# A change to a kernel

A Trainium2 kernel in raw Bass. Each change is traced through the code before it is run; then its result is given, and at the end why.

## The inputs

From the reference program:

~~~python
kernel_name = 'mk_flamingo_gated_d1_seqx_r8_bae4a1'
~~~

The reference program's inputs, by name, type and shape:

~~~text
x: float32 [8, 128, 256]
ctx_2048: float32 [8, 128, 256]
g_xattn: float32 [1]
g_ffn: float32 [1]
L0_xattn_ssm_kernel: float32 [16, 256]
L0_xattn_D: float32 [16]
L0_ffn_w_gate: float32 [1024, 256]
L0_ffn_w_up: float32 [1024, 256]
L0_ffn_w_down: float32 [256, 1024]
~~~

## The kernel

This version passes the check below.

~~~python
from contextlib import ExitStack
import concourse.bass as bass
from concourse import mybir
ALU = mybir.AluOpType
ACT = mybir.ActivationFunctionType
F32 = mybir.dt.float32
BF16 = mybir.dt.bfloat16
AX_X = mybir.AxisListType.X
LN_EPS = 1e-5
Q_EPS = 1e-5
ROUND = 12582912.0
P = 128
HD = 8
HB = HD // 2
PAIRS = 3 * HB * HB
GH = 4
def gated_block(nc, x, ctx_in, g_xattn, g_ffn, filt, D, w_gate, w_up, w_down, out):
    B, S, L = x.shape
    H = filt.shape[0]
    F = w_gate.shape[0]
    NH = 2
    BH = B // NH
    NP = B // 2
    LB = L // P
    KT = L // P
    FT = F // P
    NG = H // GH
    ROWS = LB * BH
    SLOTS = HD
    ACC = SLOTS // 4
    FW = 512
    NF = F // FW
    assert S == P and L == 2 * P and B == 8 and H * HD == P and F == 2 * FW
    with ExitStack() as ctx:
        def sb(name, shape, dt=F32):
            return ctx.enter_context(nc.sbuf_tensor(name, shape, dt))
        def ps(name, shape):
            return ctx.enter_context(nc.psum_tensor(name, shape, F32))
        def sem(name):
            return ctx.enter_context(nc.semaphore(name))
        x_sb = sb("x_sb", [P, B, L])
        ident = sb("ident", [P, P])
        flip = sb("flip", [P, P])
        identb = sb("identb", [P, P], BF16)
        skip = sb("skip", [H, 1])
        toep = sb("toep", [P, H, L])
        kT = sb("kT", [P, NH, NG, ROWS, GH, HD])
        qT = sb("qT", [P, NH, ROWS, H, HD])
        kk = sb("kk", [P, NH, NG, ROWS, GH, PAIRS])
        prod = sb("prod", [P, NH, SLOTS, ROWS, P])
        late = prod[:, 1].rearrange("p s r n -> p (s r n)")
        WN = F * L // P
        xn = late[:, WN:2 * WN].rearrange("p (b l) -> p b l", b=B)
        ctx_sb = sb("ctx_sb", [P, B, L])
        wint = [kT[:, 0].rearrange("p g r h i -> p (g r h i)").bitcast(BF16), sb("wint1", [P, WN], BF16)[:],
                sb("wint2", [P, WN], BF16)[:]]
        wgT = sb("wgT", [P, KT, F], BF16)
        wuT = sb("wuT", [P, KT, F], BF16)
        wdT = sb("wdT", [P, FT, L], BF16)
        x1 = ctx_sb
        ones = sb("ones", [P, P])
        free = kk[:, 0].rearrange("p g r h c -> p (g r h c)")
        ln2 = free[:, 0:B * L].rearrange("p (b l) -> p b l", b=B)
        xq = free[:, B * L:B * L * 3 // 2].bitcast(BF16).rearrange("p (b l) -> p b l", b=B)
        xqT = free[:, B * L * 3 // 2:2 * B * L].bitcast(BF16).rearrange("p (b k t) -> p b k t", b=B, k=KT)
        sig = sb("sig", [P, 2, FW])
        ffn = sb("ffn", [P, 2 * WN])
        hid = [ffn[:, 0:F], ffn[:, F:2 * F], free[:, 2 * B * L:2 * B * L + F], free[:, 2 * B * L + F:2 * B * L + 2 * F]]
        hq = ffn[:, 2 * F:3 * F].bitcast(BF16).rearrange("p (n f) -> p n f", n=2)
        hqT = ffn[:, 3 * F:4 * F].bitcast(BF16).rearrange("p (n f t) -> p n f t", n=2, t=P)
        wraw = [late[:, 0:WN], ffn[:, 0:WN], ffn[:, WN:2 * WN]]
        sigf = sig[:].rearrange("p n c -> p (n c)")
        filt_sb = sigf[0:H, 0:L]
        taps = sigf[0:H, L:2 * L + P]
        junk = sigf.bitcast(BF16)
        y_sb = x_sb
        gains = sb("gains", [P, 2])
        tg = sb("tg", [P, 2])
        warm = sb("warm", [P, 1])
        stats = sb("stats", [P, B, 6])
        mv = sb("mv", [P, B, 2])
        rstd = sb("rstd", [P, B])
        veps = sb("veps", [P, B])
        neghalf = sb("neghalf", [P, B])
        stats2 = sb("stats2", [P, B, 6])
        mv2 = sb("mv2", [P, B, 2])
        rstd2 = sb("rstd2", [P, B])
        veps2 = sb("veps2", [P, B])
        wabs = sb("wabs", [P, 3])
        wscale = sb("wscale", [P, 3])
        winv = sb("winv", [P, 3])
        dscale = sb("dscale", [P, 1])
        roundc = sb("roundc", [P, 1])
        unround = sb("unround", [P, 1])
        amax = sb("amax", [P, B])
        xs = sb("xs", [P, B])
        xinv = sb("xinv", [P, B])
        xrec = sb("xrec", [P, B])
        gs = sb("gs", [P, B])
        us = sb("us", [P, B])
        hm = sb("hm", [P, B])
        hs = sb("hs", [P, B])
        xam = sb("xam", [P, B])
        hrec = sb("hrec", [P, B])
        hinv = sb("hinv", [P, B])
        os_ = sb("os_", [P, B])
        taps_dram = nc.dram_tensor("taps_dram", (H, P + L), F32, kind="Internal").ap()
        conv = ps("conv", [P, 3, 512])
        gate = ps("gate", [P, 512])
        up = ps("up", [P, 2, 512])
        tr = ps("tr", [P, 512])
        acc = ps("acc", [P, 512])
        early = [gate[:], up[:, 0, :], up[:, 1, :], acc[:]]
        trb = tr[:].bitcast(BF16)
        turned = [b.bitcast(BF16) for b in early[0:3]]
        s_ctx = [sem(f"ctx_loaded{i}") for i in range(NH)]
        s_x = [sem(f"x_loaded{i}") for i in range(NH)]
        s_taps = sem("taps_loaded")
        s_skip = sem("skip_loaded")
        s_tapsz = sem("taps_cleared")
        s_tapsd = sem("taps_added")
        s_tapsw = sem("taps_written")
        s_toep = [sem(f"toep_loaded{i}") for i in range(NG)]
        s_g = sem("gains_loaded")
        s_w = [sem(f"w_loaded{i}") for i in range(3)]
        s_const = sem("constants_set")
        s_ident = sem("ident_set")
        s_tg = sem("tanh_done")
        s_st = sem("ln1_stats")
        s_mv = sem("ln1_meanvar")
        s_rs = sem("ln1_rstd")
        s_vp = sem("ln1_veps")
        s_xn = sem("ln1_done")
        s_early = sem("early_transposed")
        s_earlyc = sem("early_copied")
        s_kk0 = sem("first_pairs_formed")
        s_kk = sem("pairs_formed")
        s_conv = sem("head_convolved")
        s_prod = sem("head_products")
        s_add1 = sem("addends_halved_once")
        s_add = sem("addends_halved")
        s_wabs = sem("w_abs_summed")
        s_wsum = sem("w_abs_total")
        s_wsc = sem("w_scales")
        s_dsc = sem("down_scale")
        s_wround = sem("w_rounded")
        s_wT = sem("w_turned")
        s_wTc = sem("w_turned_copied")
        s_wint = sem("w_integers")
        s_mix = sem("pair_mixed")
        s_x1 = sem("residual_done")
        s_mv2 = sem("ln2_meanvar")
        s_ln2 = sem("x_scale_chain")
        s_gs = sem("gate_scale_done")
        s_vp2 = sem("ln2_veps")
        s_rs2 = sem("ln2_rstd")
        s_xq = sem("x_quantised")
        s_xqp = sem("xq_transposed")
        s_xqT = sem("xq_copied")
        s_gate = sem("gate_done")
        s_up = sem("up_done")
        s_sig = sem("sigmoid_done")
        s_hid = sem("hidden_done")
        s_hch = sem("hidden_scale_chain")
        s_os = sem("out_scale_done")
        s_hr = sem("hidden_rounded")
        s_hq = sem("hidden_quantised")
        s_hp = sem("hidden_transposed")
        s_hT = sem("hidden_copied")
        s_y = sem("ffn_done")
        s_fin = sem("final_done")
        s_out = sem("out_stored")
        block = ctx.enter_context(nc.Block())
        WSUM_AT = {0: 3, 1: 7, 2: 10}
        TURN_W_AT = {0: 0, 1: 1, 2: 2}
        MIX_AT = 3
        QX_AT = 5
        XQ_AT = 7
        GU_AT = {0: 8, 1: 10, 2: 12, 3: 14}
        DOWN_AT = {0: 12, 1: 14}
        @block.sync
        def _(sp):
            def load_half(dst, src, s, done):
                sp.dma_start(dst[:, s * BH:(s + 1) * BH, :],
                             src[s * BH:(s + 1) * BH].rearrange("b p l -> p b l")).then_inc(done, 16)
            sp.dma_start(filt_sb, filt).then_inc(s_taps, 16)
            load_half(ctx_sb, ctx_in, 0, s_ctx[0])
            load_half(x_sb, x, 0, s_x[0])
            sp.wait_ge(s_tapsd, 2)
            sp.dma_start(taps_dram, taps).then_inc(s_tapsw, 16)
            load_half(ctx_sb, ctx_in, 1, s_ctx[1])
            sp.wait_ge(s_tapsw, 16)
            for g in range(NG):
                sp.dma_start(toep[:, g * GH:(g + 1) * GH], bass.AP(
                    taps_dram.tensor, g * GH * (P + L), [[1, P], [P + L, GH], [1, L]])).then_inc(s_toep[g], 16)
                if g == 0:
                    load_half(x_sb, x, 1, s_x[1])
            for i, w in enumerate((w_gate, w_up, w_down)):
                sp.dma_start(wraw[i].rearrange("p (t d) -> p t d", d=w.shape[1]),
                             w.rearrange("(t p) d -> p t d", p=P)).then_inc(s_w[i], 16)
            for t in range(B):
                sp.wait_ge(s_fin, t + 1)
                sp.dma_start(out[t], y_sb[:, t, :]).then_inc(s_out, 16)
            sp.wait_ge(s_out, 16 * B)
        def hidden_bank(t):
            return (tr[:] if t < BH or t % 2 == 0 else conv[:, 0, :]).bitcast(BF16)
        def out_bank(t):
            return (acc[:] if t < BH or t % 2 == 0 else conv[:, 1, :])[:, 0:L]
        def mix_bank(p):
            return (acc[:], tr[:], conv[:, 0, :], conv[:, 1, :])[p]
        def form_pairs(eng, s, g):
            kg = kT[:, s, g].rearrange("p r h i -> p (r h) i")
            og = kk[:, s, g].rearrange("p r h c -> p (r h) c")
            n = ROWS * GH
            for blk, i0, j0 in ((0, 0, 0), (1, HB, HB), (2, 0, HB)):
                o = og[:, :, blk * HB * HB:(blk + 1) * HB * HB].rearrange("p n (i j) -> p n i j", i=HB)
                a = kg[:, :, i0:i0 + HB].unsqueeze(3).to_broadcast([P, n, HB, HB])
                b = kg[:, :, j0:j0 + HB].unsqueeze(2).to_broadcast([P, n, HB, HB])
                last = eng.tensor_tensor(o, a, b, ALU.mult)
            return last
        @block.gpsimd
        def _(pool):
            pool.dma_start(skip[:], D.unsqueeze(1)).then_inc(s_skip, 16)
            pool.dma_start(gains[:, 0:1], g_xattn.unsqueeze(0).to_broadcast([P, 1])).then_inc(s_g, 16)
            pool.dma_start(gains[:, 1:2], g_ffn.unsqueeze(0).to_broadcast([P, 1])).then_inc(s_g, 16)
            nc.gpsimd.memset(ident[:], 0.0).then_inc(s_const, 1)
            nc.gpsimd.memset(identb[:], 0.0).then_inc(s_const, 1)
            nc.gpsimd.memset(flip[:], 0.0).then_inc(s_const, 1)
            pool.wait_ge(s_const, 3)
            nc.gpsimd.affine_select(out=ident[:], in_=ident[:], compare_op=ALU.not_equal, fill=1.0,
                                    base=0, pattern=[[-1, P]], channel_multiplier=1).then_inc(s_ident, 1)
            nc.gpsimd.affine_select(out=identb[:], in_=identb[:], compare_op=ALU.not_equal, fill=1.0,
                                    base=0, pattern=[[-1, P]], channel_multiplier=1).then_inc(s_ident, 1)
            nc.gpsimd.affine_select(out=flip[:], in_=flip[:], compare_op=ALU.not_equal, fill=1.0,
                                    base=1 - P, pattern=[[1, P]], channel_multiplier=1).then_inc(s_ident, 1)
            nc.gpsimd.memset(neghalf[:], -0.5).then_inc(s_const, 1)
            nc.gpsimd.memset(ones[:], 1.0).then_inc(s_const, 1)
            pool.wait_ge(s_const, 5)
            def rstd_of_half(s):
                pool.wait_ge(s_vp, s + 1)
                half = slice(s * BH, (s + 1) * BH)
                nc.gpsimd.tensor_tensor(rstd[:, half], veps[:, half], neghalf[:, half], ALU.pow).then_inc(s_rs, 1)
            def pairs(s, g):
                form_pairs(nc.gpsimd, s, g).then_inc(s_kk, 1)
            halved = [0]
            def halve(s, h0, n=GH):
                pool.wait_ge(s_prod, s * H + h0 + n)
                c = slice(h0 * HD, (h0 + n) * HD)
                lo = prod[:, s, 0:4, :, c].rearrange("p s r (h a j) -> p (s r) h a j", a=2, j=HB)
                hi = prod[:, s, 4:8, :, c].rearrange("p s r (h a j) -> p (s r) h a j", a=2, j=HB)
                for a in range(2):
                    nc.gpsimd.tensor_tensor(lo[:, :, :, a], lo[:, :, :, a], hi[:, :, :, 1 - a], ALU.add).then_inc(s_add1, 1)
                halved[0] += 1
                pool.wait_ge(s_add1, 2 * halved[0])
                nc.gpsimd.tensor_tensor(prod[:, s, 0:2, :, c], prod[:, s, 0:2, :, c], prod[:, s, 2:4, :, c],
                                        ALU.add).then_inc(s_add, 1)
            def rstd_of(n, b0, nb):
                pool.wait_ge(s_vp2, n + 1)
                nc.gpsimd.tensor_tensor(rstd2[:, b0:b0 + nb], veps2[:, b0:b0 + nb], neghalf[:, 0:nb],
                                        ALU.pow).then_inc(s_rs2, 1)
            def integers(t):
                pool.wait_ge(s_hr, t + 1)
                if t >= 2:
                    pool.wait_ge(s_hp, t - 1)
                nc.gpsimd.tensor_scalar(hq[:, t % 2, :], hid[t % 4], -ROUND, 1.0, ALU.add,
                                        ALU.mult).then_inc(s_hq, 1)
            rstd_of_half(0)
            pool.wait_ge(s_earlyc, 2)
            pairs(0, 1)
            pairs(0, 2)
            rstd_of_half(1)
            pairs(0, 3)
            pool.wait_ge(s_earlyc, 4)
            pairs(1, 0)
            halve(0, 0)
            pairs(1, 1)
            halve(0, 4)
            halve(0, 8)
            halve(0, 12, 2)
            halve(0, 14, 2)
            pairs(1, 2)
            rstd_of(0, 0, 4)
            halve(1, 0)
            pairs(1, 3)
            halve(1, 4)
            integers(0)
            integers(1)
            halve(1, 8)
            integers(2)
            halve(1, 12, 2)
            halve(1, 14, 2)
            integers(3)
            rstd_of(1, 4, 2)
            rstd_of(2, 6, 2)
            for t in range(BH, B):
                integers(t)
        @block.scalar
        def _(act):
            def copy_k(n, s, lb):
                act.wait_ge(s_early, n + 1)
                nc.scalar.copy(kT[:, s, :, lb * BH:(lb + 1) * BH].rearrange("p g b h i -> p b g (h i)"),
                               early[n % 4].rearrange("p (b g c) -> p b g c", b=BH, g=NG)).then_inc(s_earlyc, 1)
            def copy_q(n, s, lb):
                act.wait_ge(s_early, n + 1)
                nc.scalar.copy(qT[:, s, lb * BH:(lb + 1) * BH].rearrange("p b h i -> p (b h i)"),
                               early[n % 4]).then_inc(s_earlyc, 1)
            def sum_abs(i):
                act.wait_ge(s_w[i], 16)
                if i:
                    act.wait_ge(s_wabs, i)
                else:
                    act.wait_ge(s_tapsw, 16)
                nc.scalar.activation(junk, wraw[i], ACT.Abs, accum_out=wabs[:, i:i + 1]).then_inc(s_wabs, 1)
            def round_weight(i):
                act.wait_ge(s_wsc, 2 * (i + 1))
                nc.scalar.activation(wraw[i], wraw[i], ACT.Identity, bias=roundc[:],
                                     scale=winv[:, i:i + 1]).then_inc(s_wround, 1)
            def sign_weight(i):
                act.wait_ge(s_wround, i + 1)
                if i == 0:
                    act.wait_ge(s_kk, NG - 1)
                nc.scalar.activation(wint[i], wraw[i], ACT.Sign, bias=unround[:]).then_inc(s_wint, 1)
            def copy_weight(i):
                for c in range(2):
                    n = 2 * i + c
                    act.wait_ge(s_wT, n + 1)
                    dst = (wgT, wuT)[i][:, c, :] if i < 2 else \
                        wdT[:, c * 4:(c + 1) * 4, :].rearrange("p f o -> p (f o)")
                    nc.scalar.copy(dst, turned[n % 3]).then_inc(s_wTc, 1)
            act.wait_ge(s_tapsz, 3)
            nc.scalar.activation(warm[:], roundc[:], ACT.Sigmoid)
            for lb in range(LB):
                copy_k(lb, 0, lb)
            for lb in range(LB):
                copy_k(2 + lb, 1, lb)
            act.wait_ge(s_g, 32)
            nc.scalar.activation(tg[:], gains[:], ACT.Tanh).then_inc(s_tg, 1)
            act.wait_ge(s_tapsz, 3)
            for lb in range(LB):
                copy_q(4 + lb, 0, lb)
            sum_abs(0)
            for lb in range(LB):
                copy_q(6 + lb, 1, lb)
            sum_abs(1)
            round_weight(0)
            sign_weight(0)
            sum_abs(2)
            round_weight(1)
            sign_weight(1)
            round_weight(2)
            sign_weight(2)
            for i in range(3):
                copy_weight(i)
            def copy_xq(n, b0, nb):
                act.wait_ge(s_xqp, n + 1)
                nc.scalar.copy(xqT[:, b0:b0 + nb].rearrange("p b k t -> p (b k t)"), trb[:, 0:nb * L]).then_inc(s_xqT, 1)
            def sigmoid(t):
                for f in range(NF):
                    n = NF * t + f
                    act.wait_ge(s_gate, n + 1)
                    if n >= 2:
                        act.wait_ge(s_hid, n - 1)
                    nc.scalar.activation(sig[:, n % 2, :], gate[:], ACT.Sigmoid,
                                         scale=gs[:, t:t + 1]).then_inc(s_sig, 1)
            def round_hidden(t):
                act.wait_ge(s_hch, 4 * (t + 1))
                nc.scalar.activation(hid[t % 4], hid[t % 4], ACT.Identity, bias=roundc[:],
                                     scale=hinv[:, t:t + 1]).then_inc(s_hr, 1)
            def copy_hidden(t):
                act.wait_ge(s_hp, t + 1)
                if t >= 2:
                    act.wait_ge(s_y, t - 1)
                nc.scalar.copy(hqT[:, t % 2].rearrange("p f t -> p (f t)"), hidden_bank(t)).then_inc(s_hT, 1)
            act.wait_ge(s_wabs, 3)
            act.wait_ge(s_gs, 1)
            copy_xq(0, 0, 4)
            sigmoid(0)
            round_hidden(0)
            sigmoid(1)
            round_hidden(1)
            copy_hidden(0)
            sigmoid(2)
            copy_hidden(1)
            round_hidden(2)
            sigmoid(3)
            copy_hidden(2)
            round_hidden(3)
            copy_hidden(3)
            copy_xq(1, 4, 2)
            act.wait_ge(s_gs, 2)
            sigmoid(4)
            round_hidden(4)
            copy_xq(2, 6, 2)
            sigmoid(5)
            round_hidden(5)
            act.wait_ge(s_gs, 3)
            copy_hidden(4)
            sigmoid(6)
            copy_hidden(5)
            round_hidden(6)
            sigmoid(7)
            copy_hidden(6)
            round_hidden(7)
            copy_hidden(7)
        @block.vector
        def _(dve):
            nc.vector.memset(taps, 0.0).then_inc(s_tapsz, 1)
            nc.vector.memset(roundc[:], ROUND).then_inc(s_tapsz, 1)
            nc.vector.memset(unround[:], -ROUND).then_inc(s_tapsz, 1)
            dve.wait_ge(s_taps, 16)
            dve.wait_ge(s_skip, 16)
            dve.wait_ge(s_tapsz, 3)
            nc.vector.tensor_copy(taps[:, 0:L], filt_sb[:, ::-1]).then_inc(s_tapsd, 1)
            dve.wait_ge(s_tapsd, 1)
            nc.vector.tensor_tensor(taps[:, L - 1:L], taps[:, L - 1:L], skip[:], ALU.add).then_inc(s_tapsd, 1)
            def ln_stats(s):
                half = slice(s * BH, (s + 1) * BH)
                dve.wait_ge(s_x[s], 16)
                for b in range(s * BH, (s + 1) * BH):
                    nc.vector.bn_stats(stats[:, b], x_sb[:, b]).then_inc(s_st, 1)
                dve.wait_ge(s_st, (s + 1) * BH)
                for b in range(s * BH, (s + 1) * BH):
                    nc.vector.bn_aggr(mv[:, b], stats[:, b]).then_inc(s_mv, 1)
                dve.wait_ge(s_mv, (s + 1) * BH)
                nc.vector.tensor_scalar(veps[:, half], mv[:, half, 1], LN_EPS, None, ALU.add).then_inc(s_vp, 1)
            def ln_apply(s):
                dve.wait_ge(s_rs, s + 1)
                for b in range(s * BH, (s + 1) * BH):
                    nc.vector.tensor_scalar(xn[:, b].rearrange("p (a l) -> p a l", a=LB)[:, :, ::-1],
                                            x_sb[:, b].rearrange("p (a l) -> p a l", a=LB), mv[:, b, 0:1],
                                            rstd[:, b:b + 1], ALU.subtract, ALU.mult).then_inc(s_xn, 1)
            ln_stats(0)
            dve.wait_ge(s_earlyc, 2)
            form_pairs(nc.vector, 0, 0).then_inc(s_kk0, 1)
            ln_apply(0)
            ln_stats(1)
            def products(s, h):
                n = s * H + h
                dve.wait_ge(s_conv, n + 1)
                z = conv[:, n % 3, 0:ROWS * PAIRS].rearrange("p (r c) -> p r c", r=ROWS)
                zac = z[:, :, 0:2 * HB * HB].rearrange("p r (i j) -> p r i j", i=HD)
                zb = z[:, :, 2 * HB * HB:PAIRS].rearrange("p r (i j) -> p r i j", i=HB)
                q = qT[:, s, :, h]
                pr = prod[:, s, :, :, h * HD:(h + 1) * HD].rearrange("p s r j -> p r s j")
                nc.vector.tensor_tensor(pr[:, :, :, 0:HB], q.unsqueeze(3).to_broadcast([P, ROWS, HD, HB]),
                                        zac, ALU.mult)
                nc.vector.tensor_tensor(pr[:, :, 0:HB, HB:HD], q[:, :, 0:HB].unsqueeze(3).to_broadcast([P, ROWS, HB, HB]),
                                        zb, ALU.mult)
                nc.vector.tensor_tensor(pr[:, :, HB:HD, HB:HD], q[:, :, HB:HD].unsqueeze(3).to_broadcast([P, ROWS, HB, HB]),
                                        zb.rearrange("p r i j -> p r j i"), ALU.mult).then_inc(s_prod, 1)
            def weight_scale(i):
                dve.wait_ge(s_wsum, i + 1)
                c = slice(i, i + 1)
                nc.vector.tensor_scalar(wscale[:, c], tr[:, c], 1.0 / (F * L), Q_EPS, ALU.mult, ALU.add).then_inc(s_wsc, 1)
                dve.wait_ge(s_wsc, 2 * i + 1)
                nc.vector.reciprocal(winv[:, c], wscale[:, c]).then_inc(s_wsc, 1)
            dve.wait_ge(s_earlyc, 6)
            for h in range(H):
                if h == 1:
                    ln_apply(1)
                for i in range(3):
                    if h == WSUM_AT[i] + 2:
                        weight_scale(i)
                products(0, h)
            dve.wait_ge(s_tg, 1)
            nc.vector.tensor_tensor(dscale[:], wscale[:, 2:3], tg[:, 1:2], ALU.mult).then_inc(s_dsc, 1)
            dve.wait_ge(s_wint, 1)
            def residual(p):
                dve.wait_ge(s_mix, p + 1)
                two = slice(2 * p, 2 * p + 2)
                nc.vector.scalar_tensor_tensor(
                    out=x1[:, two].rearrange("p b l -> p (b l)"), in0=mix_bank(p), scalar=tg[:, 0:1],
                    in1=x_sb[:, two].rearrange("p b l -> p (b l)"), op0=ALU.mult, op1=ALU.add).then_inc(s_x1, 1)
                dve.wait_ge(s_x1, p + 1)
                for b in (2 * p, 2 * p + 1):
                    nc.vector.bn_stats(stats2[:, b], x1[:, b]).then_inc(s_mv2, 1)
            def mean_var(b0, nb):
                dve.wait_ge(s_mv2, 2 * b0 + nb)
                for b in range(b0, b0 + nb):
                    nc.vector.bn_aggr(mv2[:, b], stats2[:, b]).then_inc(s_mv2, 1)
                dve.wait_ge(s_mv2, 2 * (b0 + nb))
                nc.vector.tensor_scalar(veps2[:, b0:b0 + nb], mv2[:, b0:b0 + nb, 1], LN_EPS, None, ALU.add).then_inc(s_vp2, 1)
            ln2_steps = [0]
            def quantise_x(n, b0, nb):
                bs = slice(b0, b0 + nb)
                def step(ins, wait=True):
                    ins.then_inc(s_ln2, 1)
                    ln2_steps[0] += 1
                    if wait:
                        dve.wait_ge(s_ln2, ln2_steps[0])
                for b in range(b0, b0 + nb):
                    step(nc.vector.tensor_scalar(ln2[:, b], x1[:, b], mv2[:, b, 0:1], None, ALU.subtract), b == b0 + nb - 1)
                step(nc.vector.tensor_reduce(amax[:, bs], ln2[:, bs], AX_X, ALU.max, apply_absolute_value=True))
                dve.wait_ge(s_rs2, n + 1)
                step(nc.vector.tensor_tensor(xam[:, bs], amax[:, bs], rstd2[:, bs], ALU.mult))
                step(nc.vector.tensor_scalar(xs[:, bs], xam[:, bs], Q_EPS, 1.0 / 127, ALU.max, ALU.mult))
                step(nc.vector.reciprocal(xrec[:, bs], xs[:, bs]))
                step(nc.vector.tensor_tensor(xinv[:, bs], xrec[:, bs], rstd2[:, bs], ALU.mult))
                for b in range(b0, b0 + nb):
                    step(nc.vector.tensor_scalar(ln2[:, b], ln2[:, b], xinv[:, b:b + 1], ROUND, ALU.mult, ALU.add),
                         b == b0 + nb - 1)
                nc.vector.tensor_scalar(xq[:, bs].rearrange("p b l -> p (b l)"), ln2[:, bs].rearrange("p b l -> p (b l)"),
                                        -ROUND, None, ALU.add).then_inc(s_xq, 1)
                nc.vector.tensor_scalar(gs[:, bs], xs[:, bs], wscale[:, 0:1], None, ALU.mult).then_inc(s_gs, 1)
                step(nc.vector.tensor_scalar(us[:, bs], xs[:, bs], wscale[:, 1:2], None, ALU.mult), False)
            def hidden(t):
                for f in range(NF):
                    n = NF * t + f
                    dve.wait_ge(s_sig, n + 1)
                    dve.wait_ge(s_up, n + 1)
                    if t >= 4:
                        dve.wait_ge(s_hq, t - 3)
                    elif n == 0:
                        dve.wait_ge(s_wint, 3)
                    nc.vector.tensor_tensor(hid[t % 4][:, f * FW:(f + 1) * FW], up[:, n % 2, :],
                                            sig[:, n % 2, :], ALU.mult).then_inc(s_hid, 1)
                dve.wait_ge(s_hid, NF * (t + 1))
                c = slice(t, t + 1)
                def step(k, ins):
                    ins.then_inc(s_hch, 1)
                    dve.wait_ge(s_hch, 4 * t + k)
                dve.wait_ge(s_ln2, us_ready[t])
                step(1, nc.vector.tensor_reduce(hm[:, c], hid[t % 4], AX_X, ALU.max, apply_absolute_value=True))
                step(2, nc.vector.tensor_scalar(hs[:, c], hm[:, c], us[:, c], Q_EPS, ALU.mult, ALU.max))
                step(3, nc.vector.reciprocal(hrec[:, c], hs[:, c]))
                nc.vector.tensor_scalar(hinv[:, c], hrec[:, c], us[:, c], 127.0, ALU.mult, ALU.mult).then_inc(s_hch, 1)
                nc.vector.tensor_scalar(os_[:, c], hs[:, c], dscale[:], 1.0 / 127, ALU.mult, ALU.mult).then_inc(s_os, 1)
            def final(t):
                dve.wait_ge(s_y, t + 1)
                dve.wait_ge(s_os, t + 1)
                nc.vector.scalar_tensor_tensor(
                    out=y_sb[:, t], in0=out_bank(t), scalar=os_[:, t:t + 1],
                    in1=x1[:, t], op0=ALU.mult, op1=ALU.add).then_inc(s_fin, 1)
            us_ready = {}
            for k in range(H):
                products(1, k)
                if k == MIX_AT:
                    residual(0)
                    residual(1)
                    mean_var(0, 4)
                if k == QX_AT:
                    quantise_x(0, 0, 4)
                    us_ready |= {t: ln2_steps[0] for t in range(4)}
                for t in range(BH):
                    if k == GU_AT.get(t):
                        hidden(t)
                    if k == DOWN_AT.get(t):
                        final(t)
            final(2)
            residual(2)
            mean_var(4, 2)
            residual(3)
            mean_var(6, 2)
            quantise_x(1, 4, 2)
            us_ready |= {t: ln2_steps[0] for t in (4, 5)}
            final(3)
            quantise_x(2, 6, 2)
            us_ready |= {t: ln2_steps[0] for t in (6, 7)}
            hidden(4)
            hidden(5)
            final(4)
            hidden(6)
            final(5)
            hidden(7)
            final(6)
            final(7)
        @block.tensor
        def _(pe):
            def turn_input(n, src, b0, lb):
                if n >= 4:
                    pe.wait_ge(s_earlyc, n - 3)
                for i in range(BH):
                    block_in = src[:, b0 + i, lb * P:(lb + 1) * P]
                    last = nc.tensor.transpose(early[n % 4][:, i * P:(i + 1) * P], block_in, ident[:])
                last.then_inc(s_early, 1)
            pe.wait_ge(s_ident, 3)
            pe.wait_ge(s_ctx[0], 16)
            for lb in range(LB):
                turn_input(lb, ctx_sb, 0, lb)
            pe.wait_ge(s_ctx[1], 16)
            for lb in range(LB):
                turn_input(2 + lb, ctx_sb, BH, lb)
            pe.wait_ge(s_xn, BH)
            for lb in range(LB):
                turn_input(4 + lb, xn, 0, lb)
            def convolve(s, h):
                n = s * H + h
                if h % GH == 0:
                    g = h // GH
                    if s == 0:
                        pe.wait_ge(s_toep[g], 16)
                    if s == 0 and g == 0:
                        pe.wait_ge(s_kk0, 1)
                    else:
                        pe.wait_ge(s_kk, s * NG + g)
                if n >= 3:
                    pe.wait_ge(s_prod, n - 2)
                z = conv[:, n % 3, 0:ROWS * PAIRS]
                pairs = kk[:, s, h // GH, :, h % GH, :]
                half = BH * PAIRS
                nc.tensor.matmul(z[:, half:2 * half], toep[:, h, 0:P], pairs[:, 0:BH], start=True, stop=False,
                                 skip_group_check=True)
                nc.tensor.matmul(z, toep[:, h, P:L], pairs, start=False, stop=True,
                                 skip_group_check=True).then_inc(s_conv, 1)
            def sum_weight(i):
                pe.wait_ge(s_wabs, i + 1)
                pe.wait_ge(s_const, 5)
                if i:
                    pe.wait_ge(s_wsc, 2 * i - 1)
                nc.tensor.matmul(tr[:, i:i + 1], ones[:], wabs[:, i:i + 1], start=True, stop=True).then_inc(s_wsum, 1)
            def turn_weight(i):
                pe.wait_ge(s_wint, i + 1)
                for c in range(2):
                    n = 2 * i + c
                    if n >= 3:
                        pe.wait_ge(s_wTc, n - 2)
                    for q in range(8):
                        if i < 2:
                            src = wint[i][:, q * L + c * P:q * L + (c + 1) * P]
                        else:
                            f, o = c * 4 + q // 2, q % 2
                            src = wint[i][:, o * F + f * P:o * F + (f + 1) * P]
                        last = nc.tensor.transpose(turned[n % 3][:, q * P:(q + 1) * P], src, identb[:])
                    last.then_inc(s_wT, 1)
            for h in range(H):
                convolve(0, h)
                if h == 2:
                    pe.wait_ge(s_xn, 2 * BH)
                    for lb in range(LB):
                        turn_input(6 + lb, xn, BH, lb)
                for i in range(3):
                    if h == WSUM_AT[i]:
                        sum_weight(i)
            def mix(p):
                s = p // 2
                pe.wait_ge(s_add, (NG + 1) * (s + 1))
                dst = mix_bank(p)
                for i in range(2):
                    for lb in range(LB):
                        c = (i * LB + lb) * P
                        for a in range(ACC):
                            last = nc.tensor.matmul(dst[:, c:c + P], prod[:, s, a, lb * BH + 2 * (p % 2) + i, :], flip[:],
                                                    start=(a == 0), stop=(a == ACC - 1))
                last.then_inc(s_mix, 1)
            def turn_xq(n, b0, nb):
                pe.wait_ge(s_xq, n + 1)
                for b in range(nb):
                    for k in range(KT):
                        c = (b * KT + k) * P
                        last = nc.tensor.transpose(trb[:, c:c + P], xq[:, b0 + b, k * P:(k + 1) * P], identb[:])
                last.then_inc(s_xqp, 1)
            def gate_up(t):
                if t in (0, 4, 6):
                    pe.wait_ge(s_xqT, {0: 1, 4: 2, 6: 3}[t])
                if t == 0:
                    pe.wait_ge(s_wTc, 6)
                for f in range(NF):
                    n = NF * t + f
                    if n:
                        pe.wait_ge(s_sig, n)
                    for k in range(KT):
                        last = nc.tensor.matmul(gate[:], xqT[:, t, k, :], wgT[:, k, f * FW:(f + 1) * FW],
                                                start=(k == 0), stop=(k == KT - 1))
                    last.then_inc(s_gate, 1)
                    if n >= 2:
                        pe.wait_ge(s_hid, n - 1)
                    for k in range(KT):
                        last = nc.tensor.matmul(up[:, n % 2, :], xqT[:, t, k, :], wuT[:, k, f * FW:(f + 1) * FW],
                                                start=(k == 0), stop=(k == KT - 1))
                    last.then_inc(s_up, 1)
            def turn_hidden(t):
                pe.wait_ge(s_hq, t + 1)
                for f in range(FT):
                    last = nc.tensor.transpose(hidden_bank(t)[:, f * P:(f + 1) * P], hq[:, t % 2, f * P:(f + 1) * P], identb[:])
                last.then_inc(s_hp, 1)
            def down(t):
                pe.wait_ge(s_hT, t + 1)
                if 0 < t <= BH:
                    pe.wait_ge(s_fin, t)
                elif t > BH + 1:
                    pe.wait_ge(s_fin, t - 1)
                elif t == 0:
                    pe.wait_ge(s_x1, 2)
                for f in range(FT):
                    last = nc.tensor.matmul(out_bank(t), hqT[:, t % 2, f, :], wdT[:, f, :],
                                            start=(f == 0), stop=(f == FT - 1))
                last.then_inc(s_y, 1)
            for k in range(H):
                convolve(1, k)
                for i in range(3):
                    if k == TURN_W_AT[i]:
                        if i == 0:
                            pe.wait_ge(s_earlyc, 8)
                        turn_weight(i)
                if k == MIX_AT:
                    mix(0)
                    mix(1)
                if k == XQ_AT:
                    turn_xq(0, 0, 4)
                for t in range(BH):
                    if k == GU_AT.get(t):
                        gate_up(t)
                    if t in DOWN_AT and k == DOWN_AT[t] - 1:
                        if t:
                            pe.wait_ge(s_hT, t)
                        turn_hidden(t)
                    if k == DOWN_AT.get(t):
                        down(t)
            pe.wait_ge(s_hT, 2)
            turn_hidden(2)
            pe.wait_ge(s_prod, 2 * H)
            down(2)
            mix(2)
            mix(3)
            pe.wait_ge(s_hT, 3)
            turn_hidden(3)
            down(3)
            pe.wait_ge(s_hT, 4)
            turn_xq(1, 4, 2)
            gate_up(4)
            pe.wait_ge(s_xqT, 2)
            turn_xq(2, 6, 2)
            gate_up(5)
            pe.wait_ge(s_xqT, 3)
            turn_hidden(4)
            gate_up(6)
            down(4)
            pe.wait_ge(s_x1, 4)
            turn_hidden(5)
            down(5)
            gate_up(7)
            pe.wait_ge(s_hT, 5)
            turn_hidden(6)
            down(6)
            pe.wait_ge(s_hT, 6)
            turn_hidden(7)
            down(7)
_INS = ['x', 'ctx_2048', 'g_xattn', 'g_ffn', 'L0_xattn_ssm_kernel', 'L0_xattn_D', 'L0_ffn_w_gate', 'L0_ffn_w_up',
        'L0_ffn_w_down']
def kernel(**inputs):
    import numpy as np
    import concourse.bacc as bacc
    from concourse.bass_utils import run_bass_kernel_spmd
    nc = bacc.Bacc("TRN2", target_bir_lowering=False, num_devices=1)
    arrays, args = {}, []
    for name in _INS:
        a = np.ascontiguousarray(inputs[name])
        arrays[name] = a
        args.append(nc.dram_tensor(name, a.shape, mybir.dt.from_np(a.dtype), kind="ExternalInput").ap())
    x = inputs['x']
    args.append(nc.dram_tensor("out", x.shape, F32, kind="ExternalOutput").ap())
    gated_block(nc, *args)
    r = run_bass_kernel_spmd(nc, [arrays], core_ids=[0])
    return r.results[0]["out"]
~~~

## The check

Each version is built for the chip and then run in the instruction-level simulator with its race detector on. The run must end, and the outputs must be finite and agree with the reference within bounds. A version can fail by a data race, a semaphore race, a deadlock, NaN or inf, wrong values, a read of memory that it has not written, or a refusal by the build. The simulator fills memory that was never written with NaN and refuses most reads of bytes that still belong to an earlier tile. The race detector takes semaphore waits and drains, with what follows from them, as order. Queue order serves between TensorE's matmuls and transposes, except in the row-tile case below; on another engine it does not order a compute instruction's write after an earlier compute instruction's read, whatever the distance. It also counts as data races, when nothing orders them, two engines on one PSUM bank and 32-partition quadrant, reads included; two matmuls from different row tiles of one tiling mode into one bank and quadrant; and two Pool instructions in which different Q7 cores both read or both write the same 16 partitions, the cores being counted from each operand's start partition. A wait on an engine's compute instruction covers its earlier compute instructions. Most reads of SBUF or PSUM bytes last written under another tensor's name are refused, padding included.

## Change 1, to the kernel above

~~~diff
--- before.py
+++ after.py
@@ -86,6 +86,7 @@
         mv2 = sb("mv2", [P, B, 2])
         rstd2 = sb("rstd2", [P, B])
         veps2 = sb("veps2", [P, B])
+        negmean = sb("negmean", [P, BH])
         wabs = sb("wabs", [P, 3])
         wscale = sb("wscale", [P, 3])
         winv = sb("winv", [P, 3])
@@ -152,6 +153,10 @@
         s_mv2 = sem("ln2_meanvar")
         s_ln2 = sem("x_scale_chain")
         s_gs = sem("gate_scale_done")
+        s_nm = sem("negated_mean")
+        s_center = sem("x1_centred")
+        s_xinv = sem("x_inverse_scale")
+        s_lnr = sem("x_rounded")
         s_vp2 = sem("ln2_veps")
         s_rs2 = sem("ln2_rstd")
         s_xq = sem("x_quantised")
@@ -171,13 +176,11 @@
         s_fin = sem("final_done")
         s_out = sem("out_stored")
         block = ctx.enter_context(nc.Block())
-        WSUM_AT = {0: 3, 1: 7, 2: 10}
-        TURN_W_AT = {0: 0, 1: 1, 2: 2}
-        MIX_AT = 3
-        QX_AT = 5
-        XQ_AT = 7
-        GU_AT = {0: 8, 1: 10, 2: 12, 3: 14}
-        DOWN_AT = {0: 12, 1: 14}
+        WSUM_AT = {0: 6, 1: 9, 2: 14}
+        TURN_W_AT = {0: -1, 1: 1, 2: 5}
+        MIX_AT = 4
+        XQ_AT = 9
+        GU_AT = {0: 10, 1: 12, 2: 14}
         @block.sync
         def _(sp):
             def load_half(dst, src, s, done):
@@ -190,14 +193,20 @@
             sp.dma_start(taps_dram, taps).then_inc(s_tapsw, 16)
             load_half(ctx_sb, ctx_in, 1, s_ctx[1])
             sp.wait_ge(s_tapsw, 16)
-            for g in range(NG):
+            def load_toep(g):
                 sp.dma_start(toep[:, g * GH:(g + 1) * GH], bass.AP(
                     taps_dram.tensor, g * GH * (P + L), [[1, P], [P + L, GH], [1, L]])).then_inc(s_toep[g], 16)
-                if g == 0:
-                    load_half(x_sb, x, 1, s_x[1])
-            for i, w in enumerate((w_gate, w_up, w_down)):
+            def load_weight(i, w):
                 sp.dma_start(wraw[i].rearrange("p (t d) -> p t d", d=w.shape[1]),
                              w.rearrange("(t p) d -> p t d", p=P)).then_inc(s_w[i], 16)
+            load_toep(0)
+            load_half(x_sb, x, 1, s_x[1])
+            load_toep(1)
+            load_weight(0, w_gate)
+            load_toep(2)
+            load_weight(1, w_up)
+            load_toep(3)
+            load_weight(2, w_down)
             for t in range(B):
                 sp.wait_ge(s_fin, t + 1)
                 sp.dma_start(out[t], y_sb[:, t, :]).then_inc(s_out, 16)
@@ -206,6 +215,8 @@
             return (tr[:] if t < BH or t % 2 == 0 else conv[:, 0, :]).bitcast(BF16)
         def out_bank(t):
             return (acc[:] if t < BH or t % 2 == 0 else conv[:, 1, :])[:, 0:L]
+        def gate_bank(n):
+            return gate[:] if n < NF * BH or n % 2 == 0 else conv[:, 2, :]
         def mix_bank(p):
             return (acc[:], tr[:], conv[:, 0, :], conv[:, 1, :])[p]
         def form_pairs(eng, s, g):
@@ -221,8 +232,6 @@
         @block.gpsimd
         def _(pool):
             pool.dma_start(skip[:], D.unsqueeze(1)).then_inc(s_skip, 16)
-            pool.dma_start(gains[:, 0:1], g_xattn.unsqueeze(0).to_broadcast([P, 1])).then_inc(s_g, 16)
-            pool.dma_start(gains[:, 1:2], g_ffn.unsqueeze(0).to_broadcast([P, 1])).then_inc(s_g, 16)
             nc.gpsimd.memset(ident[:], 0.0).then_inc(s_const, 1)
             nc.gpsimd.memset(identb[:], 0.0).then_inc(s_const, 1)
             nc.gpsimd.memset(flip[:], 0.0).then_inc(s_const, 1)
@@ -233,6 +242,8 @@
                                     base=0, pattern=[[-1, P]], channel_multiplier=1).then_inc(s_ident, 1)
             nc.gpsimd.affine_select(out=flip[:], in_=flip[:], compare_op=ALU.not_equal, fill=1.0,
                                     base=1 - P, pattern=[[1, P]], channel_multiplier=1).then_inc(s_ident, 1)
+            pool.dma_start(gains[:, 0:1], g_xattn.unsqueeze(0).to_broadcast([P, 1])).then_inc(s_g, 16)
+            pool.dma_start(gains[:, 1:2], g_ffn.unsqueeze(0).to_broadcast([P, 1])).then_inc(s_g, 16)
             nc.gpsimd.memset(neghalf[:], -0.5).then_inc(s_const, 1)
             nc.gpsimd.memset(ones[:], 1.0).then_inc(s_const, 1)
             pool.wait_ge(s_const, 5)
@@ -267,9 +278,8 @@
             rstd_of_half(0)
             pool.wait_ge(s_earlyc, 2)
             pairs(0, 1)
-            pairs(0, 2)
+            pairs(0, 3)
             rstd_of_half(1)
-            pairs(0, 3)
             pool.wait_ge(s_earlyc, 4)
             pairs(1, 0)
             halve(0, 0)
@@ -279,16 +289,16 @@
             halve(0, 12, 2)
             halve(0, 14, 2)
             pairs(1, 2)
+            pairs(1, 3)
             rstd_of(0, 0, 4)
             halve(1, 0)
-            pairs(1, 3)
             halve(1, 4)
             integers(0)
+            halve(1, 8)
             integers(1)
-            halve(1, 8)
-            integers(2)
             halve(1, 12, 2)
             halve(1, 14, 2)
+            integers(2)
             integers(3)
             rstd_of(1, 4, 2)
             rstd_of(2, 6, 2)
@@ -318,7 +328,8 @@
             def sign_weight(i):
                 act.wait_ge(s_wround, i + 1)
                 if i == 0:
-                    act.wait_ge(s_kk, NG - 1)
+                    act.wait_ge(s_kk, NG // 2)
+                    act.wait_ge(s_kk0, NG // 2)
                 nc.scalar.activation(wint[i], wraw[i], ACT.Sign, bias=unround[:]).then_inc(s_wint, 1)
             def copy_weight(i):
                 for c in range(2):
@@ -347,10 +358,21 @@
             sum_abs(2)
             round_weight(1)
             sign_weight(1)
+            copy_weight(0)
             round_weight(2)
             sign_weight(2)
-            for i in range(3):
-                copy_weight(i)
+            copy_weight(1)
+            copy_weight(2)
+            act.wait_ge(s_nm, 1)
+            for b in range(BH):
+                nc.scalar.activation(ln2[:, b], x1[:, b], ACT.Identity, bias=negmean[:, b:b + 1]).then_inc(s_center, 1)
+            act.wait_ge(s_xinv, 1)
+            for b in range(BH):
+                nc.scalar.activation(ln2[:, b], ln2[:, b], ACT.Identity, bias=roundc[:],
+                                     scale=xinv[:, b:b + 1]).then_inc(s_lnr, 1)
+            act.wait_ge(s_lnr, BH)
+            nc.scalar.activation(xq[:, 0:BH].rearrange("p b l -> p (b l)"), ln2[:, 0:BH].rearrange("p b l -> p (b l)"),
+                                 ACT.Identity, bias=unround[:]).then_inc(s_xq, 1)
             def copy_xq(n, b0, nb):
                 act.wait_ge(s_xqp, n + 1)
                 nc.scalar.copy(xqT[:, b0:b0 + nb].rearrange("p b k t -> p (b k t)"), trb[:, 0:nb * L]).then_inc(s_xqT, 1)
@@ -360,7 +382,7 @@
                     act.wait_ge(s_gate, n + 1)
                     if n >= 2:
                         act.wait_ge(s_hid, n - 1)
-                    nc.scalar.activation(sig[:, n % 2, :], gate[:], ACT.Sigmoid,
+                    nc.scalar.activation(sig[:, n % 2, :], gate_bank(n), ACT.Sigmoid,
                                          scale=gs[:, t:t + 1]).then_inc(s_sig, 1)
             def round_hidden(t):
                 act.wait_ge(s_hch, 4 * (t + 1))
@@ -375,30 +397,30 @@
             act.wait_ge(s_gs, 1)
             copy_xq(0, 0, 4)
             sigmoid(0)
+            sigmoid(1)
             round_hidden(0)
-            sigmoid(1)
-            round_hidden(1)
             copy_hidden(0)
             sigmoid(2)
+            round_hidden(1)
             copy_hidden(1)
+            sigmoid(3)
             round_hidden(2)
-            sigmoid(3)
             copy_hidden(2)
             round_hidden(3)
             copy_hidden(3)
             copy_xq(1, 4, 2)
             act.wait_ge(s_gs, 2)
             sigmoid(4)
-            round_hidden(4)
             copy_xq(2, 6, 2)
             sigmoid(5)
-            round_hidden(5)
+            round_hidden(4)
             act.wait_ge(s_gs, 3)
             copy_hidden(4)
             sigmoid(6)
+            round_hidden(5)
             copy_hidden(5)
+            sigmoid(7)
             round_hidden(6)
-            sigmoid(7)
             copy_hidden(6)
             round_hidden(7)
             copy_hidden(7)
@@ -433,6 +455,7 @@
             dve.wait_ge(s_earlyc, 2)
             form_pairs(nc.vector, 0, 0).then_inc(s_kk0, 1)
             ln_apply(0)
+            form_pairs(nc.vector, 0, 2).then_inc(s_kk0, 1)
             ln_stats(1)
             def products(s, h):
                 n = s * H + h
@@ -481,6 +504,21 @@
                 dve.wait_ge(s_mv2, 2 * (b0 + nb))
                 nc.vector.tensor_scalar(veps2[:, b0:b0 + nb], mv2[:, b0:b0 + nb, 1], LN_EPS, None, ALU.add).then_inc(s_vp2, 1)
             ln2_steps = [0]
+            def quantise_first():
+                bs = slice(0, BH)
+                def step(ins):
+                    ins.then_inc(s_ln2, 1)
+                    ln2_steps[0] += 1
+                    dve.wait_ge(s_ln2, ln2_steps[0])
+                dve.wait_ge(s_center, BH)
+                step(nc.vector.tensor_reduce(amax[:, bs], ln2[:, bs], AX_X, ALU.max, apply_absolute_value=True))
+                dve.wait_ge(s_rs2, 1)
+                step(nc.vector.tensor_tensor(xam[:, bs], amax[:, bs], rstd2[:, bs], ALU.mult))
+                step(nc.vector.tensor_scalar(xs[:, bs], xam[:, bs], Q_EPS, 1.0 / 127, ALU.max, ALU.mult))
+                step(nc.vector.reciprocal(xrec[:, bs], xs[:, bs]))
+                nc.vector.tensor_tensor(xinv[:, bs], xrec[:, bs], rstd2[:, bs], ALU.mult).then_inc(s_xinv, 1)
+                nc.vector.tensor_scalar(gs[:, bs], xs[:, bs], wscale[:, 0:1], None, ALU.mult).then_inc(s_gs, 1)
+                step(nc.vector.tensor_scalar(us[:, bs], xs[:, bs], wscale[:, 1:2], None, ALU.mult))
             def quantise_x(n, b0, nb):
                 bs = slice(b0, b0 + nb)
                 def step(ins, wait=True):
@@ -536,32 +574,35 @@
                 products(1, k)
                 if k == MIX_AT:
                     residual(0)
+                if k == MIX_AT + 1:
                     residual(1)
                     mean_var(0, 4)
-                if k == QX_AT:
-                    quantise_x(0, 0, 4)
+                    nc.vector.tensor_scalar(negmean[:], mv2[:, 0:BH, 0], -1.0, None, ALU.mult).then_inc(s_nm, 1)
+                if k == MIX_AT + 3:
+                    quantise_first()
                     us_ready |= {t: ln2_steps[0] for t in range(4)}
                 for t in range(BH):
-                    if k == GU_AT.get(t):
+                    if k == GU_AT.get(t, H) + 1:
                         hidden(t)
-                    if k == DOWN_AT.get(t):
-                        final(t)
-            final(2)
+            final(0)
+            hidden(3)
+            final(1)
             residual(2)
             mean_var(4, 2)
             residual(3)
             mean_var(6, 2)
             quantise_x(1, 4, 2)
             us_ready |= {t: ln2_steps[0] for t in (4, 5)}
-            final(3)
+            final(2)
             quantise_x(2, 6, 2)
             us_ready |= {t: ln2_steps[0] for t in (6, 7)}
+            final(3)
             hidden(4)
             hidden(5)
+            hidden(6)
             final(4)
-            hidden(6)
+            hidden(7)
             final(5)
-            hidden(7)
             final(6)
             final(7)
         @block.tensor
@@ -589,10 +630,10 @@
                     g = h // GH
                     if s == 0:
                         pe.wait_ge(s_toep[g], 16)
-                    if s == 0 and g == 0:
-                        pe.wait_ge(s_kk0, 1)
+                    if s == 0 and g % 2 == 0:
+                        pe.wait_ge(s_kk0, g // 2 + 1)
                     else:
-                        pe.wait_ge(s_kk, s * NG + g)
+                        pe.wait_ge(s_kk, s * NG // 2 + (g // 2 if s == 0 else g) + 1)
                 if n >= 3:
                     pe.wait_ge(s_prod, n - 2)
                 z = conv[:, n % 3, 0:ROWS * PAIRS]
@@ -631,6 +672,8 @@
                 for i in range(3):
                     if h == WSUM_AT[i]:
                         sum_weight(i)
+            pe.wait_ge(s_earlyc, 8)
+            turn_weight(0)
             def mix(p):
                 s = p // 2
                 pe.wait_ge(s_add, (NG + 1) * (s + 1))
@@ -657,9 +700,9 @@
                 for f in range(NF):
                     n = NF * t + f
                     if n:
-                        pe.wait_ge(s_sig, n)
+                        pe.wait_ge(s_sig, n if n <= NF * BH else n - 1)
                     for k in range(KT):
-                        last = nc.tensor.matmul(gate[:], xqT[:, t, k, :], wgT[:, k, f * FW:(f + 1) * FW],
+                        last = nc.tensor.matmul(gate_bank(n), xqT[:, t, k, :], wgT[:, k, f * FW:(f + 1) * FW],
                                                 start=(k == 0), stop=(k == KT - 1))
                     last.then_inc(s_gate, 1)
                     if n >= 2:
@@ -689,8 +732,6 @@
                 convolve(1, k)
                 for i in range(3):
                     if k == TURN_W_AT[i]:
-                        if i == 0:
-                            pe.wait_ge(s_earlyc, 8)
                         turn_weight(i)
                 if k == MIX_AT:
                     mix(0)
@@ -699,19 +740,20 @@
                     turn_xq(0, 0, 4)
                 for t in range(BH):
                     if k == GU_AT.get(t):
+                        if t == 2:
+                            turn_hidden(0)
                         gate_up(t)
-                    if t in DOWN_AT and k == DOWN_AT[t] - 1:
-                        if t:
-                            pe.wait_ge(s_hT, t)
-                        turn_hidden(t)
-                    if k == DOWN_AT.get(t):
-                        down(t)
+            down(0)
+            pe.wait_ge(s_hT, 1)
+            turn_hidden(1)
+            gate_up(3)
+            down(1)
+            pe.wait_ge(s_prod, 2 * H)
+            mix(2)
+            mix(3)
             pe.wait_ge(s_hT, 2)
             turn_hidden(2)
-            pe.wait_ge(s_prod, 2 * H)
             down(2)
-            mix(2)
-            mix(3)
             pe.wait_ge(s_hT, 3)
             turn_hidden(3)
             down(3)
@@ -727,8 +769,8 @@
             down(4)
             pe.wait_ge(s_x1, 4)
             turn_hidden(5)
+            gate_up(7)
             down(5)
-            gate_up(7)
             pe.wait_ge(s_hT, 5)
             turn_hidden(6)
             down(6)
~~~

### Trace

1. The diff in order.
- New `negmean` [P,4].
- New semaphores `s_nm`, `s_center`, `s_xinv`, `s_lnr`.
- Schedule constants: `WSUM_AT` becomes {0: 6, 1: 9, 2: 14}, `TURN_W_AT[0]` becomes -1, `MIX_AT` 4, `XQ_AT` 9, `GU_AT` 10/12/14. `QX_AT` and `DOWN_AT` go.
- sync: toeplitz and weight loads interleave (`toep`, `wraw`, `s_toep`, `s_w`).
- `gate_bank(n)` adds bank `conv[:, 2]`.
- Pool: gains DMAs move later. `pairs(0, 2)` leaves, `pairs(1, 3)` and `integers` shift.
- ACT: `sign_weight(0)` waits on `s_kk` 2 and `s_kk0` 2. `copy_weight` is interleaved. Centring, rounding and `xq` for the first half are added. sigmoid/round order changes.
- DVE: `form_pairs(0, 2)`, `quantise_first`, the `negmean` write, and a new order of hidden/final.
- PE: new pair waits, `turn_weight(0)` between the halves, `gate_bank`, a new tail.

2. Sizes: H·HD = 128 with HD = 8, so H = 16. NG = 4, BH = 4, ROWS = 8, WN = 1024·256/128 = 2048. `late` has 8·8·128 = 8192 words, and `free` has 4·8·4·48 = 6144.

3. Early weight loads: do they land on live bytes? `wraw[0]` is `late[0:2048]` and `xn` is `late[2048:4096]`, so they are disjoint. `wraw[1]` and `wraw[2]` are the two halves of `ffn`, first touched otherwise by `hidden(0)`. `junk` over `taps` is held by `act.wait_ge(s_tapsw, 16)`. Nothing is overwritten.

4. Pair counts. `s_kk` now counts (0,1), (0,3), (1,0), (1,1), (1,2), (1,3), giving 1 to 6. PE waits at s=0: g=1 on 1, g=3 on 2; at s=1: 2+g+1 = 3, 4, 5, 6. `s_kk0` waits are 1 for g=0 and 2 for g=2. Each number names the right group.

5. `wint[0]` lies on `kT[:, 0]`. Its readers are pairs (0,0) and (0,2) on DVE, (0,1) and (0,3) on Pool. `act.wait_ge(s_kk, NG // 2)` and `act.wait_ge(s_kk0, NG // 2)` cover all four.

6. `WSUM_AT` is read in two places. On PE, `if h == WSUM_AT[i]: sum_weight(i)` fires at h = 6, 9 and 14, inside range(16). On DVE the unchanged test is `if h == WSUM_AT[i] + 2: weight_scale(i)` inside `for h in range(H)`. By hand:
- i=0: h = 8, runs, `s_wsc` 1 then 2.
- i=1: h = 11, runs, `s_wsc` 3 then 4.
- i=2: h = 16. The loop ends at h = 15.
Before the change the last was 10 + 2 = 12, which ran.

7. Does another call of `weight_scale` exist? The printed DVE program has only that loop; the diff adds none after it. So `wscale[:, 2:3]` and `winv[:, 2:3]` are never written, and `s_wsc` stops at 4.

8. First consumer of the gap, on DVE directly after `products(0, 15)`: `dve.wait_ge(s_tg, 1)`, then `nc.vector.tensor_tensor(dscale[:], wscale[:, 2:3], tg[:, 1:2], ALU.mult)`. There is no `s_wsc` wait in front of it, since program order plus later waits used to serve. `s_tg` is raised by ACT after four `copy_k` calls and `s_g` 32, so it opens. The multiply therefore reads a column that no instruction wrote, and the simulator holds NaN there.

9. Is DVE certain to arrive there? Its loop needs `s_conv` up to 16. PE at h=9 waits `s_wabs` 2, which `sum_abs(1)` gives after `copy_q(7)`, without needing `s_wsc`. PE at h=9 also waits `s_wsc` 1, given by `weight_scale(0)` at h=8 on DVE, which needs only `s_wsum` 1 from PE h=6 and conv 8. PE at h=14 waits `s_wabs` 3: ACT first runs `round_weight(0)` on `s_wsc` 2 and `sign_weight(0)`, both open. PE also waits `s_wsc` 3, from h=11 on DVE, needing `s_wsum` 2 from PE h=9. `products(0, 15)` needs conv 16, and `convolve(0, 15)` needs `s_prod` 13, available. Nothing blocks before step 8's read.

10. Second consumer: ACT `round_weight(2)` has `act.wait_ge(s_wsc, 2 * (i + 1))` = 6 against a maximum of 4. ACT stops for ever. `copy_weight(1)`, the centring and the sigmoids never run; PE stops in `turn_weight(2)` on `s_wint` 3, and the store DMAs on `s_fin` never leave. This is a certain hang, but it is declared only once everything has stopped, and DVE has issued the `dscale` read by then.

11. Earlier races? `tr` between `sum_weight` and `weight_scale`: matmul i waits `s_wsc` 2i-1, whose increment is the DVE read of `tr`, so the bank is exclusive. `turn_weight(0)` writes gate, up0 and up1 after `pe.wait_ge(s_earlyc, 8)`, which covers ACT's reads of those banks. DVE's new `form_pairs(0, 2)` only reads `kT`, already covered by `s_earlyc` 2.

12. Later parts, briefly. `ln2` in `free[0:2048]` is written by ACT after `s_nm`, which follows `s_mix` and so PE's reads of `kk[:, 0]`. `negmean` is fresh; its input `mv2` is covered by the wait in `mean_var`. `gate_bank`: n=9 uses conv bank 2, after `s_prod` 32; n=10 waits `s_sig` 9, which covers gate's n=8 read; n=11 waits `s_sig` 10, which covers n=9. These close.

13. Weighing. One fault has two certain consequences: a multiply on a never-written column, and a wait for 6 that can only see 4. The read is on DVE before the second half and is met first; the starved wait would be reported if that read went unnoticed, and the same read might be labelled as NaN. The forecast is a failure by reading unwritten `wscale[:, 2:3]`, with the hang as the next candidate.

Verdict before the run: it reads memory that it has not written, or goes out of bounds (chance of passing: 2 in 100).

### Result

The version read memory that it had not written, or went out of bounds.

~~~text
RuntimeError: Attempt to read data for sbuf tensor wscale (id: 39) accessed memory that's uninitialized
~~~

## Trying a fix

Steps 6 to 8 found it: the message's `wscale` is read by the `dscale` multiply, since `WSUM_AT[2] = 14` puts `weight_scale(2)` at h = 16 in a loop ending at 15. One call after the loop supplies the column and `s_wsc` 5 and 6.

~~~diff
--- before.py
+++ after.py
@@ -486,4 +486,5 @@
                         weight_scale(i)
                 products(0, h)
+            weight_scale(2)
             dve.wait_ge(s_tg, 1)
             nc.vector.tensor_tensor(dscale[:], wscale[:, 2:3], tg[:, 1:2], ALU.mult).then_inc(s_dsc, 1)
~~~

The call waits `s_wsum` 3, raised at PE h = 14, and its inner wait for `s_wsc` 5 orders the write before `dscale`; `round_weight(2)` gets its 6. The new risk is its read of `tr` after `s_prod` 16, but `mix(1)` overwrites `tr` only after `convolve(1, 4)` has waited `s_prod` 18, raised later on DVE. The reordered tail, unseen so far, counts out without a cycle; a hidden race there is the remaining doubt. Chance of passing: 88 in 100.

The patched version passed the check.

The pass confirms that the added call supplies the unwritten column and that the reordered tail, counted but unseen before, ends without a race or a hang; the patched version was not run on a chip. The patch cures the fault and gives up no part of the change. Its call no longer follows `WSUM_AT[2]`: a value of 13 or less would emit `weight_scale(2)` twice. Setting the entry to 13 alone is another place to mend, untested.

## Why change 1 failed

The rule that a read of memory the version has not written fails it is the check's, and the run bears it out. Before change 1, `WSUM_AT[2]` was 10, so the DVE test held at h = 12, inside `for h in range(H)`, and the wait inside `weight_scale(2)` covered the write.

A chip would be harmed too by the code's own arithmetic: `round_weight(2)` waits for `s_wsc` 6 while only 4 increments exist, so ACT would stop for ever (not run).

The trace in hindsight. The forecast was right. Step 6 decided it, and step 8 found the first reader.

Three side remarks are false. Step 11 says `turn_weight(0)` "writes gate, up0 and up1"; with i = 0 it has only n = 0 and 1, so it writes `turned[0]` and `turned[1]`, which are gate and up0, and up1 is first written as a weight bank by `turn_weight(1)`. Step 11 also says the new `form_pairs(0, 2)` "only reads `kT`"; it also writes `kk[:, 0, 2]`, which PE awaits through `s_kk0` 2. Step 8 says "program order plus later waits used to serve"; the `wscale` write was covered earlier, by `dve.wait_ge(s_wsc, 2 * i + 1)` = 5 inside `weight_scale(2)`.

The result settles that the read is met first. The hang of step 10 is a second consequence of the same missing call (not run), and the patched version removes it too.

To carry over. When a schedule constant is moved, evaluate every loop test that uses it, offsets included, against that loop's last index, and check that each guarded call is still emitted exactly once.
